# A change to a kernel

A Trainium2 kernel in Tile. Each change is traced through the code before it is run; then its result is given, and at the end why.

## The inputs

The reference program's inputs, by name, type and shape:

~~~text
x: float32 [4, 256, 256]
fside_BxSxS_0: float32 [4, 256, 256]
cond_512: float32 [4, 64]
L0_cond_w: float32 [256]
L0_cond_u: float32 [256]
L0_attn_w_qkv: float32 [256, 8192]
L0_attn_w_z: float32 [256, 4096]
L0_attn_w_b: float32 [256, 32]
L0_attn_w_a: float32 [256, 32]
L0_attn_conv_w: float32 [8192, 4]
L0_attn_dt_bias: float32 [32]
L0_attn_a_log: float32 [32]
L0_attn_norm_w: float32 [128]
L0_attn_w_out: float32 [4096, 256]
L0_cond2_w: float32 [256]
L0_cond2_u: float32 [256]
L0_ffn_gate_w: float32 [64, 256]
L0_ffn_gate_bias: float32 [64]
L0_ffn_w1: float32 [64, 64, 256]
L0_ffn_w2: float32 [64, 256, 64]
L0_ffn_shared_up: float32 [256, 256]
L0_ffn_shared_down: float32 [256, 256]
L1_cond_w: float32 [256]
L1_cond_u: float32 [256]
L1_attn_W_in: float32 [1024, 256]
L1_attn_conv_w: float32 [512, 512]
L1_attn_W_x: float32 [160, 512]
L1_attn_W_dt: float32 [512, 128]
L1_attn_b_dt: float32 [512]
L1_attn_D: float32 [512]
L1_attn_W_out: float32 [256, 512]
L1_cond2_w: float32 [256]
L1_cond2_u: float32 [256]
L1_ffn_w_router: float32 [256, 8]
L1_ffn_w_fc: float32 [8, 256, 256]
L1_ffn_w_proj: float32 [8, 256, 256]
~~~

## The kernel

This version passes the check below. Parts that the changes do not touch are left out, as marked.

~~~python
from contextlib import ExitStack
import numpy as np
import concourse.bass as bass
import concourse.tile as tile
from concourse import mybir
from concourse._compat import with_exitstack
F32 = mybir.dt.float32
AF = mybir.ActivationFunctionType
ALU = mybir.AluOpType
AX = mybir.AxisListType
PSUM = bass.MemoryType.PSUM
P = 128
B, T, C = 4, 256, 256
NTOK = B * T
NH = 16
BIG = 3.0e38
KM, LT, IDENT, SL = range(4)
def _constants():
# ... lines 19 to 22 left out
    m[:, LT] = r <= c
# ... lines 24 to 32 stand in the diff
    return np.ascontiguousarray(np.broadcast_to(m[None], (P, 8, 8)))
# ... lines 34 to 38 left out
def _all(a):
    return np.ascontiguousarray(np.broadcast_to(a[None], (P, *a.shape)))
def _lay_out(i):
# ... lines 42 to 48 stand in the diff
    wu = [i[f"{n}_{v}"] for n in ("L0_cond", "L0_cond2", "L1_cond", "L1_cond2") for v in "wu"]
    d["wu"] = np.ascontiguousarray(np.stack(wu).reshape(4, 2, 2, P).transpose(3, 0, 1, 2))
# ... lines 51 to 58 left out
    wz = _rows(i["L0_attn_w_z"]).reshape(P, 2, NH, 256)
    d["wz"] = np.ascontiguousarray(wz.transpose(2, 0, 1, 3))
    wo = i["L0_attn_w_out"].reshape(NH, 2, P, C)
# ... lines 62 to 84 left out
def _over(ap, axis, n):
    ap = ap.unsqueeze(axis)
    shape = list(ap.shape)
    shape[axis] = n
    return ap.to_broadcast(shape)
# ... lines 90 to 100 left out
            setattr(self, name, Ordered(tc, getattr(tc.nc, name)))
# ... lines 102 to 108 stand in the diff
            self.slots.made += 1
    def __call__(self):
        if self.tile is None:
            self.tile = self.pool.tile(
                self.shape, F32, name=self.name, tag=self.tag, bufs=self.bufs
            )
# ... lines 115 to 131 stand in the diff
        o.before, o.after, o.bufs = set(), [], []
        o.order = n = len(self.ops)
        for accesses, write in ((r, False), (w, True)):
            for at in accesses:
                buf, parts = at if isinstance(at, tuple) else (at, None)
                for other, its, wrote in buf.history:
                    if (write or wrote) and (parts is None or its is None or parts & its):
                        o.before.add(other)
                if write and parts is None:
                    buf.history.clear()
# ... lines 142 to 152 stand in the diff
    def urgency(self):
        latest = [0.0] * len(self.ops)
        for o in reversed(self.ops):
            ends = [latest[i] - self.hop(o, self.ops[i]) for i in o.after]
            if o.due is not None:
                ends.append(o.due)
            latest[o.order] = min(ends) - o.cost
        return latest
    def place(self, o):
        t = 0.0
        for buf in o.bufs:
            if buf.placed:
                continue
            slots, spare = buf.slots, 0
# ... lines 167 to 169 left out
            else:
# ... lines 171 to 188 stand in the diff
                rest.pop()
            self.base = latest[rest[-1]]
            for e, ops in waiting.items():
                starts = []
                for o in ops:
                    place = self.place(o)
# ... lines 195 to 210 left out
                    if at <= first
# ... lines 212 to 254 stand in the diff
    return 0.16 + 0.00104 * n
def _pool(n):
    return 0.1 + 0.0023 * n
# ... lines 258 to 283 stand in the diff
        R = self.buf([P, 32, 32], "Rt", 1)
# ... lines 285 to 358 stand in the diff
                            u.wo()[:, v, cc * P : cc * P + P],
                            u.oT()[:, v, :],
# ... lines 361 to 378 stand in the diff
            "SP",
            0.1,
            lambda: p.e.sync.dma_start(out=to(), in_=p.t[name][self.h]),
            [],
            [to],
            late=3.0,
        )
        return to
    def four(self, x, n):
        return x[self.s][:, n, 2 * self.h : 2 * self.h + 2, :].rearrange("p v b -> p (v b)")
    def problems(self, ps, lhsT, rhs, transpose=False):
        e = self.p.e
        for q in range(4):
            o = ps()[:, q * P : q * P + P]
            if transpose:
                e.tensor.transpose(o, lhsT(q), rhs(q))
            else:
                e.tensor.matmul(o, lhsT(q), rhs(q), start=True, stop=True)
    def convolved(self, w, at, ci, name):
# ... lines 398 to 404 stand in the diff
                    ps(),
                    w()[:, k, at * P : at * P + P],
                    p.act[s][:, k, :],
                    start=k == 0,
                    stop=k == 1,
# ... lines 410 to 416 stand in the diff
            lambda: e.scalar.activation(acc(), psv(), AF.Copy, scale=p.convw[:, ci, 3:4]),
# ... lines 418 to 420 left out
        for d in (1, 2, 3):
            def tap(d=d):
                to = acc()[:, :, d:]
# ... lines 424 to 433 left out
    def products(self):
        p, s, h = self.p, self.s, self.h
        e, op = p.e, p.tape.op
# ... lines 437 to 443 stand in the diff
                def emit(n=n, j=j, acc=acc):
                    e.scalar.activation(
                        kq[n]()[:, :, j, :], acc()[:, :, n * P : n * P + P], AF.Silu
                    )
                op("ACT", _act(256), emit, [acc], [(kq[n], {j})], table="silu")
# ... lines 449 to 455 stand in the diff
                    e.tensor.matmul(
                        ps()[:, b * 256 : b * 256 + 256],
                        kq[n]()[:, b, 0, :],
                        kq[n]()[:, b].rearrange("p j d -> p (j d)"),
# ... lines 460 to 466 stand in the diff
                    ps().rearrange("p (b j d) -> p b j d", b=2, j=2),
                    _over(p.consts[:, KM : LT + 1, :], 1, 2),
                    ALU.mult,
                )
# ... lines 471 to 477 stand in the diff
                for n in range(2):
# ... lines 479 to 485 stand in the diff
                        self.k_tok(), ps()[:, :256].rearrange("p (b d) -> p b d", b=2)
                    )
                op("ACT", _act(256), keep, [ps], [self.k_tok])
            def squares(j=j, ps=ps):
                for q in range(4):
                    e.scalar.activation(
# ... lines 492 to 494 left out
                        accum_out=sums()[:, j, q : q + 1],
# ... lines 496 to 507 stand in the diff
        )
# ... lines 509 to 515 left out
        def weights():
            tt(c(), p.beta[s][:, :, 2 * h : 2 * h + 2, :], _over(ki(), 2, 2), ALU.mult)
# ... lines 518 to 524 stand in the diff
                self.four(p.decE, 0),
                ALU.mult,
# ... lines 527 to 530 left out
        op(
# ... lines 532 to 535 left out
            [self.kn],
        )
# ... lines 538 to 548 stand in the diff
            op("POOL", 1.05, steps, [gate], [slg])
            op(
                "PE",
                _mm(128, 4),
                lambda ps=ps, slg=slg: self.problems(
                    ps, lambda q: slg()[:, q, :], lambda q: p.const(LT)
# ... lines 555 to 560 stand in the diff
                _act(512),
                lambda ps=ps, dec=dec: e.scalar.activation(
# ... lines 563 to 566 left out
                table="exp",
# ... lines 568 to 572 left out
            for j in range(2):
                def masked(n=n, j=j, dec=dec, at=at):
                    to = self.rows(n) if j == 0 else at()
                    tt(
                        to.rearrange("p (v b) d -> p v b d", v=2),
                        dec().rearrange("p (v b) d -> p v b d", v=2),
                        _over(kqm[n]()[:, j], 1, 2),
# ... lines 580 to 586 stand in the diff
    def rows(self, n):
        at = 8 * self.place + 4 * n
        return self.group.X()[:, at : at + 4, :]
    def values(self):
        p, h = self.p, self.h
        e, op = p.e, p.tape.op
        w = self.load("wv")
        self.vo = self.buf([P, 2, 2, 2, P], "vo", 2)
        for v in range(2):
            acc = self.convolved(w, v, 2 * NH + 2 * h + v, f"v{v}")
            op(
                "ACT",
                _act(512),
                lambda acc=acc: e.scalar.activation(acc(), acc(), AF.Silu),
                [],
                [acc],
                table="silu",
            )
            ps = p.ps(f"vt{v}_{self.tag}")
            def turn(acc=acc, ps=ps):
                for n in range(2):
                    for b in range(2):
                        at = (2 * n + b) * P
# ... lines 610 to 616 stand in the diff
                    self.vo()[:, :, v],
                    ps().rearrange("p (n b d) -> p n b d", n=2, b=2),
                    norms.to_broadcast([P, 2, 2, P]),
                    ALU.mult,
                )
            op("DVE", _dve(512), scaled, [ps, self.kn], [(self.vo, {(0, v), (1, v)})])
    def inverse(self):
# ... lines 624 to 630 stand in the diff
            for q in range(8):
                e.tensor.matmul(
                    out[_quarter(i, n), q * n : q * n + n],
                    lhsT[:, q, :],
                    rhs[:, q, :],
                    start=True,
                    stop=True,
                )
        def got(ps, i, n=32):
            return ps()[_quarter(i, n), : 8 * n].rearrange("p (q d) -> p q d", d=n)
        copies = {
            "DVE": (_dve, lambda to, x: e.vector.tensor_copy(to, x)),
# ... lines 643 to 647 left out
        U = self.buf([P, 8, 32], "U", 2)
        for k in range(2):
            i, j = 2 * k, 2 * k + 1
            ps = p.ps(f"lu{k}_{self.tag}")
            op(
                "PE",
                _mm(32, 8),
                lambda i=i, j=j, ps=ps: product(
                    ps(), j, X(i, j), group.Tc()[_quarter(i), at, :]
# ... lines 657 to 662 stand in the diff
            i, j = 2 * k, 2 * k + 1
            ps = p.ps(f"lx{k}_{self.tag}")
# ... lines 665 to 671 left out
            if k == 0:
                op(
                    "DVE",
# ... lines 675 to 693 stand in the diff
        op(
            "PE",
# ... lines 696 to 700 left out
        to = (group.X, self.parts(blocks=[(0, 2)]))
        evict("ACT", 512, lambda: group.X()[:64, at, 64:], ps, 0, 64, to)
    def outputs(self):
        p, s = self.p, self.s
        e, op = p.e, p.tape.op
        vo, kq, gate = self.vo, self.kq[1], p.gateb[s]
        wz = self.load("wz")
        cost = _mm(128, 4)
        def v3(ps):
            return ps().rearrange("p (q d) -> p q d", d=P)
        def vob(n):
            return vo()[:, n].rearrange("p v b d -> p (v b) d")
        def vop(n):
# ... lines 714 to 733 stand in the diff
        def decayed():
            w = self.dc().rearrange("p (v b) -> p v b", v=2).unsqueeze(3)
            e.gpsimd.tensor_tensor(
                kd(), _over(self.k_tok(), 1, 2), w.to_broadcast([P, 2, 2, P]), ALU.mult
# ... lines 738 to 747 stand in the diff
            lambda q: self.attnT[0]()[:, q, :],
            lambda q: vn0()[:, q, :],
# ... lines 750 to 752 left out
        ps = product(
            "ks",
            lambda q: kq()[:, q % 2, 0, :],
# ... lines 756 to 786 stand in the diff
                    for k in range(2):
                        e.tensor.matmul(
                            ps()[:, b * 256 : b * 256 + 256],
                            p.tokens(4 * s + 2 * b + n)[:, k, :],
                            wz()[:, k, :],
# ... lines 792 to 806 stand in the diff
            lambda q: vn1()[:, q, :],
            [self.attnT[1], vn1],
# ... lines 809 to 816 left out
    def normed(self):
        p = self.p
# ... lines 819 to 825 stand in the diff
            def o(n=n):
                return vo()[:, n].rearrange("p v b d -> p (v b) d")
# ... lines 828 to 835 left out
            def root(n=n, rs=rs, flat=flat):
                tt(rs(), rs(), _over(self.eo()[:, 2 * n : 2 * n + 2], 1, 2), ALU.add)
                tt(flat(), flat(), p.neghalf[:, :4], ALU.pow)
# ... lines 839 to 856 stand in the diff
        for v in range(2):
            ps = p.ps(f"ot{v}_{self.tag}")
            def turn(v=v, ps=ps):
                for b in range(2):
                    for n in range(2):
                        at = (2 * b + n) * P
# ... lines 863 to 869 stand in the diff
                lambda v=v, ps=ps: e.scalar.activation(
                    self.oT()[:, v, :], ps(), AF.Copy, scale=p.normw
                ),
# ... lines 873 to 879 stand in the diff
        nc = self.nc
        keep = self.keep = ctx.enter_context(tc.tile_pool(name="keep", bufs=1))
        def load(name, engine=None):
            src = t[name]
            to = keep.tile(list(src.shape), F32, name=f"sb_{name}", tag=name)
            (engine or nc.sync).dma_start(out=to, in_=src)
            return to
# ... lines 887 to 894 left out
        self.xT = [loaded("xT", 0, nc.scalar)]
        self.wba = load("wba", nc.scalar)
        self.dta = load("dta", nc.scalar)
# ... lines 898 to 904 stand in the diff
        self.neghalf = keep.tile([P, 8], F32, name="neghalf", tag="neghalf")
# ... lines 906 to 908 left out
        self.eps = keep.tile([P, 2, 4], F32, name="eps", tag="eps")
# ... lines 910 to 925 stand in the diff
    def buf(self, pool, shape, tag, name, bufs):
        return Buf(self.tape, pool, shape, tag, f"{tag}_{name}", bufs)
# ... lines 928 to 934 stand in the diff
        return self.consts[:, at, :]
    def cond_scalars(self):
        nc, keep = self.nc, self.keep
# ... lines 938 to 951 left out
    def ratio_piece(self, c, cc, b, tape=None):
        s, at = b // 2, b % 2 * T
# ... lines 954 to 956 left out
        else:
# ... lines 958 to 966 stand in the diff
            return Buf(tape, self.scr, [P, T], n, f"{n}_{c}_{cc}_{b}", 1)
        ek, ekv, euk, dv = new("ek"), new("ekv"), new("euk"), new("dv")
        v, tt, act = e.vector, e.gpsimd.tensor_tensor, e.scalar.activation
        op("DVE", 0.5, lambda: v.tensor_scalar_min(ek(), f, 30.0), [], [ek], port=True)
# ... lines 971 to 1009 left out
        op("DVE", 0.5, lambda: v.tensor_scalar_max(den(), den(), 1e-8), [], [den], port=True)
# ... lines 1011 to 1027 left out
    def ratio_pieces(self, c, halves=(0, 1)):
        return [(c, cc, 2 * s + b) for s in halves for b in range(2) for cc in range(2)]
    def conditioned(self, c, s, tape=None):
        direct = tape is None
        if direct:
            tape, e = Now(), self.nc
        else:
# ... lines 1035 to 1048 stand in the diff
        keep, scr, e, tape = self.keep, self.scr, self.e, self.tape
        v, act = e.vector, e.scalar.activation
        shape = [P, 2, 32, 2]
        gate = self.gateb[s]
# ... lines 1053 to 1059 left out
        ps = self.ps(f"gates{s}")
# ... lines 1061 to 1075 left out
        def sigmoid():
            for t in range(4):
                act(self.beta[s][:, t % 2, :, t // 2], psv()[:, t, 0, :], AF.Sigmoid)
# ... lines 1079 to 1081 left out
        tape.op("ACT", 0.9, sigmoid, [ps], [gate], table="sigmoid")
# ... lines 1083 to 1089 stand in the diff
            v.scalar_tensor_tensor(ee(), yf, -1.0, yf, ALU.mult, ALU.min)
# ... lines 1091 to 1116 left out
        sums = self.ps(f"decay{s}")
# ... lines 1118 to 1133 left out
    def attention(self):
        tc = self.tc
        self.g, self.beta, self.eG, self.decE, self.eGn = {}, {}, {}, {}, {}
        with ExitStack() as es:
            self.psum = es.enter_context(tc.tile_pool(name="psum", bufs=1, space=PSUM))
            self.up = es.enter_context(tc.tile_pool(name="up", bufs=1))
            for s in range(2):
                for piece in self.ratio_pieces(0, (s,)):
# ... lines 1142 to 1148 stand in the diff
            self.tape.run()
    def linear(self, ps, wT, at, rhs, start=True, stop=True):
        k_n = rhs.shape[1]
        for k in range(k_n):
# ... lines 1153 to 1172 left out
        ps = pool.tile([P, 512], F32, name="logits", tag="tr")
# ... lines 1174 to 1195 left out
        for (cc, half), ps in acc.items():
# ... lines 1197 to 1209 left out
    def experts64(self, between):
        nc, tc, t = self.nc, self.tc, self.t
        with ExitStack() as es:
            fp = es.enter_context(tc.tile_pool(name="fp", bufs=1))
            wp = es.enter_context(tc.tile_pool(name="fw", bufs=3))
# ... lines 1215 to 1217 left out
            def load(name):
                to = fp.tile(list(t[name].shape), F32, name=f"sb_{name}", tag=name)
                nc.sync.dma_start(out=to, in_=t[name])
                return to
# ... lines 1222 to 1308 left out
    def gated_mix(self):
        nc, tc, t = self.nc, self.tc, self.t
        with ExitStack() as es:
            wp = es.enter_context(tc.tile_pool(name="gm", bufs=1))
            psp = es.enter_context(tc.tile_pool(name="gmps", bufs=4, space=PSUM))
            def load(name):
                to = wp.tile(list(t[name].shape), F32, name=f"sb_{name}", tag=name)
                nc.sync.dma_start(out=to, in_=t[name])
                return to
# ... lines 1318 to 1323 left out
                    ps = psp.tile([P, 512], F32, name=f"in{m}{half}", tag="ps")
# ... lines 1325 to 1332 left out
                    ps = psp.tile([P, 512], F32, name=f"mix{m}{half}", tag="ps")
# ... lines 1334 to 1339 left out
                    ps = psp.tile([P, 512], F32, name=f"out{cc}{half}", tag="ps")
                    self.linear(ps, woutT, cc, zs[:, :, cols])
                    self.add_to_x({(cc, half): ps})
    def experts8(self):
        nc, tc, t = self.nc, self.tc, self.t
        with ExitStack() as es:
            fp = es.enter_context(tc.tile_pool(name="ep", bufs=1))
            wp = es.enter_context(tc.tile_pool(name="ew", bufs=3))
# ... lines 1348 to 1394 left out
    def spread(self, c, at, step, halves=(0, 1)):
# ... lines 1396 to 1399 left out
@with_exitstack
# ... lines 1401 to 1406 stand in the diff
# ... lines 1407 to 1429 left out
~~~

## The check

Each version is built for the chip and then run in the instruction-level simulator with its race detector on. The run must end, and the outputs must be finite and agree with the reference within bounds. A version can fail by a data race, a semaphore race, a deadlock, NaN or inf, wrong values, a read of memory that it has not written, or a refusal by the build. The simulator fills memory that was never written with NaN and refuses most reads of bytes that still belong to an earlier tile. Tile gives a tile its slot at its first write; tiles of one tag take their slots in the order in which the code first writes them, while other ready work may be reordered; a deadlock over slots is found when the kernel is built. The race detector takes semaphore waits and drains, with what follows from them, as order. Queue order serves between TensorE's matmuls and transposes, except in the row-tile case below; on another engine it does not order a compute instruction's write after an earlier compute instruction's read, whatever the distance. It also counts as data races, when nothing orders them, two engines on one PSUM bank and 32-partition quadrant, reads included; two matmuls from different row tiles of one tiling mode into one bank and quadrant; and two Pool instructions in which different Q7 cores both read or both write the same 16 partitions, the cores being counted from each operand's start partition. A wait on an engine's compute instruction covers its earlier compute instructions. Most reads of SBUF or PSUM bytes last written under another tensor's name are refused, padding included.

## Change 1, to the kernel above

~~~diff
--- before.py
+++ after.py
@@ -24,9 +24,6 @@
     m[:, IDENT] = r == c
     m[:, SL] = r > c
     return m
-def _rows_of_eye():
-    eye = np.eye(32, dtype=np.float32).reshape(16, 2, 32).swapaxes(0, 1)
-    return np.ascontiguousarray(np.tile(eye, (P // 2, 1, 1)).reshape(P, 512))
 def _lower8():
     g = np.arange(8)
     m = (g[None, :] < g[:, None]).astype(np.float32)
@@ -42,7 +39,6 @@
     d = {}
     d["consts"] = _constants()
     d["lower8"] = _lower8()
-    d["eye"] = _rows_of_eye()
     d["xT"] = _halves(_rows(i["x"].reshape(NTOK, C).T))
     d["fT"] = _halves(_rows(i["fside_BxSxS_0"].reshape(NTOK, C).T))
     d["cond"] = _all(i["cond_512"])
@@ -102,7 +98,7 @@
 class Buf:
     def __init__(self, tape, pool, shape, tag, name, bufs, tile=None):
         self.pool, self.shape, self.tag, self.name, self.bufs = pool, shape, tag, name, bufs
-        self.tile, self.history, self.left, self.placed = tile, [], 0, False
+        self.tile, self.history, self.uses = tile, [], 0
         if bufs is not None:
             self.slots = tape.slots.setdefault(tag, Slots(bufs))
             self.turn = self.slots.made
@@ -115,17 +111,17 @@
         return self.tile
 class Slots:
     def __init__(self, bufs):
-        self.free, self.made, self.turn, self.in_turn = [0.0] * bufs, 0, 0, True
+        self.count, self.made, self.in_turn = bufs, 0, True
 class Op:
     __slots__ = (
-        "engine cost late emit before after waits bufs port table due start ready order"
+        "engine cost late emit before after waits bufs new room port table due start end ready order"
     ).split()
 class Tape:
     ENGINES = ("PE", "DVE", "ACT", "POOL", "SP")
     HOP = 0.2
     def __init__(self):
         self.ops, self.slots = [], {}
-    def op(self, engine, cost, emit, r=(), w=(), port=False, table=None, due=None, late=0.0):
+    def op(self, engine, cost, emit, r=(), w=(), port=False, table=None, due=None, late=0.0, to=None):
         o = Op()
         o.engine, o.cost, o.emit, o.late, o.table, o.due = engine, cost, emit, late, table, due
         o.port = port or engine == "POOL"
@@ -142,11 +138,13 @@
                 buf.history.append((n, parts, write))
                 if buf.bufs is not None and buf not in o.bufs:
                     o.bufs.append(buf)
-                    buf.left += 1
+                    buf.uses += 1
+        if to is not None and to not in o.bufs:
+            o.bufs.append(to)
+            to.uses += 1
         o.before.discard(n)
         for i in o.before:
             self.ops[i].after.append(n)
-        o.waits, o.ready, o.start = len(o.before), 0.0, None
         self.ops.append(o)
     def hop(self, a, b):
         return a.late + (self.HOP if a.engine != b.engine else 0.0)
@@ -171,18 +169,23 @@
                 spare = int(min((self.latest[o.order] - self.base) / SPARE, 2.0))
             if len(slots.free) <= spare:
                 return None
-            t = max(t, sorted(slots.free)[spare])
+            t = max(t, sorted(slots.free)[spare][0])
         return t
-    def run(self):
-        latest = self.latest = self.urgency()
+    def plan(self, latest):
+        self.latest = latest
         rest = sorted(range(len(latest)), key=latest.__getitem__, reverse=True)
         free = dict.fromkeys(self.ENGINES, 0.0)
         port, table = 0.0, None
         waiting = {e: [] for e in self.ENGINES}
+        for slots in self.slots.values():
+            slots.free, slots.turn = [(0.0, -1)] * slots.count, 0
         for o in self.ops:
+            o.waits, o.ready, o.start, o.room = len(o.before), 0.0, None, []
+            for buf in o.bufs:
+                buf.left, buf.placed = buf.uses, False
             if not o.waits:
                 waiting[o.engine].append(o)
-        todo = len(self.ops)
+        todo, last = len(self.ops), 0.0
         while todo:
             best = None
             while self.ops[rest[-1]].start is not None:
@@ -212,43 +215,71 @@
                 )
                 best = (most[2], self.ops[most[1]])
             if best is None:
-                raise RuntimeError("no operation can start")
+                return None
             at, o = best
             todo -= 1
             waiting[o.engine].remove(o)
             o.start, end = at, at + o.cost
+            o.new = [buf for buf in o.bufs if not buf.placed]
             if o.table not in (None, table):
                 table = o.table
                 end += LOAD
+            o.end = end
+            last = max(last, end)
             free[o.engine] = end
             if o.port:
                 port = max(port, end)
-            for buf in o.bufs:
-                if not buf.placed:
-                    buf.placed = True
-                    buf.slots.free.remove(min(buf.slots.free))
-                    buf.slots.turn += 1
+            for buf in o.new:
+                buf.placed = True
+                _, was = slot = min(buf.slots.free)
+                buf.slots.free.remove(slot)
+                buf.slots.turn += 1
+                if was >= 0:
+                    o.room.append(was)
             for buf in o.bufs:
                 buf.left -= 1
                 if not buf.left:
-                    buf.slots.free.append(end + o.late + self.HOP)
+                    buf.slots.free.append((end + o.late + self.HOP, o.order))
             for i in o.after:
                 other = self.ops[i]
                 other.waits -= 1
                 other.ready = max(other.ready, end + self.hop(o, other))
                 if not other.waits:
                     waiting[other.engine].append(other)
-        for o in sorted(self.ops, key=lambda o: (o.start, o.order)):
-            o.emit()
+        return last
+    def pushed(self, last):
+        ends = [last] * len(self.ops)
+        latest = [0.0] * len(self.ops)
+        nexts = dict.fromkeys(self.ENGINES, last)
+        for o in sorted(self.ops, key=lambda o: (o.end, o.order), reverse=True):
+            end = min(ends[o.order], nexts[o.engine])
+            at = latest[o.order] = nexts[o.engine] = end - (o.end - o.start)
+            for i in o.before:
+                ends[i] = min(ends[i], at - self.hop(self.ops[i], o))
+            for i in o.room:
+                ends[i] = min(ends[i], at - self.ops[i].late - self.HOP)
+        return latest
+    def run(self):
+        latest, plans = self.urgency(), []
+        for n in range(ROUNDS):
+            last = self.plan(latest)
+            if last is None:
+                break
+            plans.append((last, n, [(o.start, o.order, o.new) for o in self.ops]))
+            latest = self.pushed(last)
+        for _, n, new in sorted(min(plans)[2], key=lambda x: x[:2]):
+            for buf in new:
+                buf()
+            self.ops[n].emit()
 class Now:
     def __init__(self):
         self.slots = {}
     def op(self, engine, cost, emit, *_, **__):
         emit()
-SWITCH, LOAD, SPARE = 6.0, 1.3, 40.0
-UNIT = 40.0
+ROUNDS, SWITCH, LOAD, SPARE, AHEAD, EACH = 6, 6.0, 1.3, 1000.0, 125.0, 20.0
+UNIT = 33.0
 def _mm(n, count=1):
-    return count * {512: 0.86, 256: 0.43, 128: 0.222, 64: 0.17, 32: 0.08}[n]
+    return count * {512: 0.86, 256: 0.43, 128: 0.222, 64: 0.2, 32: 0.112}[n]
 def _act(n):
     return 0.2 + 0.00078 * n
 def _dve(n):
@@ -258,26 +289,30 @@
 def _quarter(i, n=32):
     return slice(n * i, n * i + n)
 class Group:
+    SIZE = 4
     def __init__(self, p, s, g):
-        self.p, self.tag = p, f"{s}_{g}"
-        self.units = [Unit(p, s, 2 * g + i, self, i) for i in range(2)]
-        self.X = self.buf([P, 16, P], "X", 2)
-        self.Tc = self.buf([P, 16, 32], "Tc", 2)
-        self.T64 = p.T64[g % 2]
-        self.due = (s * NH // 2 + g + 1) * 2 * UNIT
-    def buf(self, shape, tag, bufs, pool=None):
-        return self.p.buf(pool or self.p.up, shape, tag, self.tag, bufs)
+        self.p, self.s, self.tag = p, s, f"{s}_{g}"
+        self.units = [Unit(p, s, self.SIZE * g + i, self, i) for i in range(self.SIZE)]
+        self.X = self.buf([P, 32, P], "X", 2)
+        self.Tc = self.buf([P, 32, 32], "Tc", 1)
+        self.T64 = p.T64
+        self.start = (s * NH + self.SIZE * g) * UNIT
+    def buf(self, shape, tag, bufs, pool=None, name=""):
+        return self.p.buf(pool or self.p.up, shape, tag, name + self.tag, bufs)
     def declare(self):
         for u in self.units:
             u.products()
         self.small_inverses()
-        for u in self.units:
-            u.values()
-            u.inverse()
-            u.outputs()
-        for u in self.units:
-            u.normed()
-        self.project()
+        for i in range(0, self.SIZE, 2):
+            two = self.units[i : i + 2]
+            self.diagonals(i)
+            for u in two:
+                u.values()
+                u.inverse()
+                u.outputs()
+            for u in two:
+                u.normed()
+            self.project(two, self.start + (i + 2) * UNIT)
     def small_inverses(self):
         p = self.p
         e, op = p.e, p.tape.op
@@ -285,74 +320,83 @@
         for m in range(4):
             def emit(m=m):
                 at = _quarter(m)
-                block = self.X()[at, :, at].rearrange("p q i -> p i q")
-                e.vector.transpose(R()[at], _over(block, 3, 2))
+                e.vector.transpose(R()[at], self.X()[at, :, at].rearrange("p q i -> p i q"))
             op("DVE", _dve(1024), emit, [self.X], [(R, {m})])
-        X = self.buf([P, 16, 32], "xs", 1, p.psum)
+        X = self.buf([P, 32, 32], "xs", 1, p.psum)
         op(
             "ACT",
-            _act(512),
-            lambda: e.scalar.copy(X().rearrange("p c i -> p (c i)"), p.eye),
+            _act(1024),
+            lambda: e.scalar.copy(X(), R().rearrange("p i j -> p j i")),
+            [R],
+            [X],
+        )
+        for j in range(1, 31):
+            i = 31 - j
+            prod = self.buf([P, 256], "prod", 2)
+            def emit(j=j, i=i, prod=prod):
+                part = prod()[:, : j * i].rearrange("p (c i) -> p c i", i=i)
+                e.vector.tensor_tensor(
+                    part,
+                    X()[:, :j, j : j + 1].to_broadcast([P, j, i]),
+                    _over(R()[:, j + 1 :, j], 1, j),
+                    ALU.mult,
+                )
+                to = X()[:, :j, j + 1 :]
+                e.vector.tensor_tensor(to, to, part, ALU.add)
+            op("DVE", 2 * _dve(j * i), emit, [R], [X, prod])
+        op(
+            "DVE",
+            0.2,
+            lambda: e.vector.memset(X().rearrange("p c i -> p (c i)")[:, ::33], 1.0),
             [],
             [X],
         )
-        for j in range(31):
-            c, i = j // 2 + 1, 31 - j
-            prod = self.buf([P, 136], "prod", 3)
-            def emit(j=j, c=c, i=i, prod=prod):
-                part = prod()[:, : c * i].rearrange("p (c i) -> p c i", i=i)
-                e.vector.tensor_tensor(
-                    part,
-                    X()[:, :c, j : j + 1].to_broadcast([P, c, i]),
-                    _over(R()[:, j + 1 :, j], 1, c),
-                    ALU.mult,
-                )
-                to = X()[:, :c, j + 1 :]
-                e.vector.tensor_tensor(to, to, part, ALU.add)
-            op("DVE", 2 * _dve(c * i), emit, [R], [X, prod])
-        Xc = self.buf([P, 16, 32], "Xc", 1)
+        Xc = self.buf([P, 32, 32], "Rt", 1, name="c")
         op(
             "DVE",
-            _dve(512),
+            _dve(1024),
+            lambda: e.vector.transpose(self.Tc().rearrange("p q c -> p c q"), X()),
+            [X],
+            [self.Tc],
+        )
+        op(
+            "DVE",
+            _dve(1024),
             lambda: e.vector.transpose(
-                self.Tc().rearrange("p q (c t) -> p c q t", t=2), X()
+                Xc().rearrange("p q i -> p i q"), X().rearrange("p c i -> p i c")
             ),
             [X],
-            [self.Tc],
-        )
-        op(
-            "DVE",
-            _dve(512),
-            lambda: e.vector.transpose(
-                Xc().rearrange("p q c -> p (q c)"), self.Tc().rearrange("p q c -> p (q c)")
-            ),
-            [self.Tc],
             [Xc],
         )
         for m in (1, 0, 3, 2):
             at = _quarter(m)
-            if m < 2:
-                op(
-                    "ACT",
-                    _act(512),
-                    lambda at=at: e.scalar.copy(self.T64[0][at, :, at], self.Tc()[at]),
-                    [self.Tc],
-                    [(self.T64[1], {(i, m, m) for i in range(2)})],
-                )
             op(
                 "ACT",
-                _act(512),
+                _act(1024),
                 lambda at=at: e.scalar.copy(self.X()[at, :, at], Xc()[at]),
                 [Xc],
-                [(self.X, {(i, n, m, m) for i in range(2) for n in range(2)})],
-            )
-    def project(self):
-        p, s = self.p, self.units[0].s
+                [(self.X, {(i, n, m, m) for i in range(self.SIZE) for n in range(2)})],
+            )
+    def diagonals(self, i):
+        p = self.p
+        for m in (1, 0):
+            at = _quarter(m)
+            p.tape.op(
+                "ACT",
+                _act(512),
+                lambda at=at: p.e.scalar.copy(
+                    self.T64[0][at, :, at], self.Tc()[at, 8 * i : 8 * i + 16, :]
+                ),
+                [self.Tc],
+                [(self.T64[1], {(j % 2, m, m) for j in (i, i + 1)})],
+            )
+    def project(self, units, due):
+        p, s = self.p, self.s
         e, op = p.e, p.tape.op
         for cc in range(2):
-            ps = p.ps(f"wo{cc}_{self.tag}")
+            ps = p.ps(f"wo{cc}_{units[0].tag}")
             def emit(cc=cc, ps=ps):
-                for i, u in enumerate(self.units):
+                for i, u in enumerate(units):
                     for v in range(2):
                         e.tensor.matmul(
                             ps(),
@@ -361,18 +405,18 @@
                             start=i == 0 and v == 0,
                             stop=i == 1 and v == 1,
                         )
-            op("PE", _mm(512, 4), emit, [x for u in self.units for x in (u.wo, u.oT)], [ps])
+            op("PE", _mm(512, 4), emit, [x for u in units for x in (u.wo, u.oT)], [ps])
             def add(cc=cc, ps=ps):
                 to = p.xT[s][:, cc, :]
                 e.vector.tensor_tensor(to, to, ps(), ALU.add)
-            op("DVE", _dve(512), add, [ps], [(p.xTb[s], {cc})], due=self.due)
+            op("DVE", _dve(512), add, [ps], [(p.xTb[s], {cc})], due=due)
 class Unit:
     def __init__(self, p, s, h, group, place):
         self.p, self.s, self.h, self.group, self.place = p, s, h, group, place
         self.tag = f"{h}_{s}"
     def buf(self, shape, tag, bufs, pool=None, name=None):
         return self.p.buf(pool or self.p.up, shape, tag, f"{name or ''}{self.tag}", bufs)
-    def load(self, name, bufs=2):
+    def load(self, name, bufs=1):
         p = self.p
         to = self.buf([P, 2, 256], name, bufs)
         p.tape.op(
@@ -398,7 +442,7 @@
         p, s = self.p, self.s
         e, op = p.e, p.tape.op
         ps = p.ps(f"cv{name}_{self.tag}")
-        acc = self.buf([P, 2, T], "acc", 4, name=name)
+        acc = self.buf([P, 2, T], "acc" + name[0], {"q": 1, "k": 2, "v": 1}[name[0]], name=name)
         def product():
             for k in range(2):
                 e.tensor.matmul(
@@ -410,7 +454,7 @@
                 )
         def psv():
             return ps().rearrange("p (b t) -> p b t", b=2)
-        op("PE", _mm(512, 2), product, [w, p.actb[s]], [ps])
+        op("PE", _mm(512, 2), product, [w, p.actb[s]], [ps], to=acc)
         op(
             "ACT",
             0.69,
@@ -437,7 +481,7 @@
         ident = p.const(IDENT)
         gate = p.gateb[s]
         w = self.load("wqk")
-        kq = self.kq = [self.buf([P, 2, 2, P], "kq0", 2), self.buf([P, 2, 2, P], "kq1", 3)]
+        kq = self.kq = [self.buf([P, 2, 2, P], "kq0", 2), self.buf([P, 2, 2, P], "kq1", 6)]
         for j, at in ((1, 0), (0, 1)):
             acc = self.convolved(w, at, at * NH + h, "qk"[j == 0])
             for n in range(2):
@@ -449,7 +493,7 @@
         kqm = []
         for n in range(2):
             ps = p.ps(f"gram{n}_{self.tag}")
-            m = self.buf([P, 2, 2, P], "kqm", 4, name=n)
+            m = self.buf([P, 2, 2, P], "kqm", 3, name=n)
             kqm.append(m)
             def gram(n=n, ps=ps):
                 for b in range(2):
@@ -460,7 +504,7 @@
                         start=True,
                         stop=True,
                     )
-            op("PE", _mm(256, 2), gram, [kq[n]], [ps])
+            op("PE", _mm(256, 2), gram, [kq[n]], [ps], to=m)
             def masked(m=m, ps=ps):
                 e.vector.tensor_tensor(
                     m().rearrange("p j b d -> p b j d"),
@@ -471,7 +515,7 @@
             op("DVE", _dve(512), masked, [ps], [m])
         sums = self.buf([P, 2, 4], "sums", 3)
         junk = self.buf([P, P], "junk", 2)
-        self.k_tok = self.buf([P, 2, P], "k_tok", 4)
+        self.k_tok = self.buf([P, 2, P], "k_tok", 6)
         for j in range(2):
             ps = p.ps(f"kt{j}_{self.tag}")
             def turn(j=j, ps=ps):
@@ -479,7 +523,8 @@
                     for b in range(2):
                         at = (2 * n + b) * P
                         e.tensor.transpose(ps()[:, at : at + P], kq[n]()[:, b, j, :], ident)
-            op("PE", 0.44, turn, [(kq[0], {j}), (kq[1], {j})], [ps])
+            to = self.k_tok if j == 0 else sums
+            op("PE", 0.44, turn, [(kq[0], {j}), (kq[1], {j})], [ps], to=to)
             if j == 0:
                 def keep(ps=ps):
                     e.scalar.copy(
@@ -496,12 +541,12 @@
                     )
             op("ACT", 1.95, squares, [ps], [junk, (sums, {j})])
         k2, ki = self.buf([P, 4], "k2", 3), self.buf([P, 2, 2], "ki", 3)
-        c = self.c = self.buf([P, 2, 2, 2], "c", 5)
-        self.kn, self.eo, self.dc = (self.buf([P, 4], x, 5) for x in ("kn", "eo", "dc"))
+        c = self.c = self.buf([P, 2, 2, 2], "c", 7)
+        self.kn, self.eo, self.dc = (self.buf([P, 4], x, 7) for x in ("kn", "eo", "dc"))
         tt = e.gpsimd.tensor_tensor
         op(
             "POOL",
-            0.15,
+            0.2,
             lambda: tt(k2(), sums()[:, 0, :], p.eps[:, 0, :], ALU.add),
             [(sums, {0})],
             [k2],
@@ -518,7 +563,7 @@
         op("POOL", 0.2, weights, [ki, gate], [c])
         op(
             "POOL",
-            0.15,
+            0.2,
             lambda: tt(
                 self.dc(),
                 c()[:, 0].rearrange("p v b -> p (v b)"),
@@ -538,11 +583,11 @@
         def small():
             tt(self.eo(), sums()[:, 1, :], p.eps[:, 0, :], ALU.add)
             tt(self.eo(), self.eo(), p.eps[:, 1, :], ALU.mult)
-        op("POOL", 0.3, small, [(sums, {1})], [self.eo])
+        op("POOL", 0.4, small, [(sums, {1})], [self.eo])
         self.attnT = {}
         for n in range(2):
             slg, dec = self.buf([P, 4, P], "slg", 1, name=n), self.buf([P, 4, P], "dec", 2, name=n)
-            at = self.attnT[n] = self.buf([P, 4, P], "attnT", 6, name=n)
+            at = self.attnT[n] = self.buf([P, 4, P], "attnT", 12, name=n)
             ps = p.ps(f"dec{n}_{self.tag}")
             def steps(n=n, slg=slg):
                 tt(slg(), _over(p.const(SL), 1, 4), _over(self.four(p.g, n), 2, P), ALU.mult)
@@ -555,6 +600,7 @@
                 ),
                 [slg],
                 [ps],
+                to=dec,
             )
             op(
                 "ACT",
@@ -580,7 +626,8 @@
                         ALU.mult,
                     )
                 out = (self.group.X, self.parts(n)) if j == 0 else at
-                op("POOL", 1.28, masked, [dec, kqm[n]], [out])
+                due = self.group.start - AHEAD + self.place * EACH if j == 0 else None
+                op("POOL", 1.28, masked, [dec, kqm[n]], [out], due=due)
     BLOCKS = [(0, 0), (1, 1), (2, 2), (3, 3), (0, 1), (2, 3), (0, 2)]
     def parts(self, *ns, blocks=None):
         return {(self.place, n, *b) for n in ns or (0, 1) for b in blocks or self.BLOCKS}
@@ -610,7 +657,7 @@
                         e.tensor.transpose(
                             ps()[:, at : at + P], acc()[:, b, n * P : n * P + P], p.const(IDENT)
                         )
-            op("PE", 0.44, turn, [acc], [ps])
+            op("PE", 0.44, turn, [acc], [ps], to=self.vo)
             def scaled(v=v, ps=ps):
                 norms = self.kn().rearrange("p (n b) -> p n b", n=2).unsqueeze(3)
                 e.vector.tensor_tensor(
@@ -624,7 +671,8 @@
         p, group = self.p, self.group
         e, op = p.e, p.tape.op
         at = slice(8 * self.place, 8 * self.place + 8)
-        T64 = group.T64[0][:, at, :]
+        two = self.place % 2
+        T64 = group.T64[0][:, 8 * two : 8 * two + 8, :]
         def X(i, j):
             return group.X()[_quarter(i), at, _quarter(j)]
         def product(out, i, lhsT, rhs, n=32):
@@ -657,6 +705,7 @@
                 ),
                 [(group.X, self.parts(blocks=[(i, j)])), group.Tc],
                 [ps],
+                to=U,
             )
             evict(("DVE", "ACT")[k], 256, lambda j=j: U()[_quarter(j)], ps, j, 32, (U, {k}))
         for k in range(2):
@@ -675,19 +724,20 @@
                     _dve(256),
                     lambda ps=ps: e.vector.transpose(T64[32:64, :, :32], got(ps, 0)),
                     [ps],
-                    [(group.T64[1], {(self.place, 1, 0)})],
+                    [(group.T64[1], {(two, 1, 0)})],
                 )
             to = (group.X, self.parts(blocks=[(i, j)]))
             evict(("DVE", "ACT")[k], 256, lambda i=i, j=j: X(i, j), ps, i, 32, to)
         U64 = self.buf([P, 8, 64], "U64", 1)
         ps = p.ps(f"lu64_{self.tag}")
-        halves = {(self.place, i, j) for i, j in ((0, 0), (1, 1), (1, 0))}
+        halves = {(two, i, j) for i, j in ((0, 0), (1, 1), (1, 0))}
         op(
             "PE",
             _mm(64, 8),
             lambda ps=ps: product(ps(), 1, group.X()[:64, at, 64:], T64, 64),
             [(group.X, self.parts(blocks=[(0, 2)])), (group.T64[1], halves)],
             [ps],
+            to=U64,
         )
         evict("DVE", 512, lambda: U64()[64:], ps, 1, 64, U64)
         ps = p.ps(f"lx64_{self.tag}")
@@ -714,20 +764,21 @@
             return (vo, {(n, 0), (n, 1)})
         def four(tag, bufs, name=None):
             return self.buf([P, 4, P], tag, bufs, name=name)
-        def product(name, lhsT, rhs, r):
+        def product(name, lhsT, rhs, r, to=None):
             ps = p.ps(f"{name}_{self.tag}")
-            op("PE", cost, lambda: self.problems(ps, lhsT, rhs), r, [ps])
+            op("PE", cost, lambda: self.problems(ps, lhsT, rhs), r, [ps], to=to)
             return ps
         def copied(to, ps, w):
             op("ACT", _act(512), lambda: e.scalar.copy(to(), v3(ps)), [ps], [w])
         def new_values(n, rhs, r):
+            vn = four("vn", 2, n)
             ps = product(
                 f"vn{n}",
                 lambda q: self.rows(n)[:, q, :],
                 lambda q: rhs()[:, q, :],
                 [(self.group.X, self.parts(n)), r],
-            )
-            vn = four("vn", 2, n)
+                vn,
+            )
             copied(vn, ps, vn)
             return vn
         kd = self.buf([P, 2, 2, P], "kd", 1)
@@ -738,10 +789,10 @@
             )
         op("POOL", 1.05, decayed, [self.k_tok, self.dc], [kd])
         vn0 = new_values(0, lambda: vob(0), vop(0))
+        state = four("state", 1)
         ps = product(
-            "st", lambda q: kd()[:, q // 2, q % 2, :], lambda q: vn0()[:, q, :], [kd, vn0]
-        )
-        state = four("state", 1)
+            "st", lambda q: kd()[:, q // 2, q % 2, :], lambda q: vn0()[:, q, :], [kd, vn0], state
+        )
         copied(state, ps, state)
         ps = product(
             "at0",
@@ -756,31 +807,33 @@
             lambda q: state()[:, q, :],
             [(kq, {0}), state],
         )
-        rest = four("rest", 1)
         def without(ps=ps):
             negated = self.four(p.eGn, 1)
             for q in range(4):
                 e.vector.scalar_tensor_tensor(
-                    rest()[:, q, :],
+                    vob(1)[:, q, :],
                     ps()[:, q * P : q * P + P],
                     negated[:, q : q + 1],
                     vob(1)[:, q, :],
                     ALU.mult,
                     ALU.add,
                 )
-        op("DVE", 4 * 0.34, without, [ps, vop(1), gate], [rest])
+        op("DVE", 4 * 0.34, without, [ps, gate], [vop(1)])
+        qs = four("qs", 1)
         ps = product(
             "qs",
             lambda q: kq()[:, q % 2, 1, :],
             lambda q: state()[:, q, :],
             [(kq, {1}), state],
-        )
-        qs = four("qs", 1)
+            qs,
+        )
         def grown(ps=ps):
             e.vector.tensor_tensor(qs(), v3(ps), _over(self.four(p.eG, 1), 2, P), ALU.mult)
         op("DVE", _dve(512), grown, [ps, gate], [qs])
-        zs = self.zs = self.buf([P, 2, 2, 2, P], "zs", 2)
+        self.zs = []
         for n in range(2):
+            zs = self.buf([P, 2, 2, P], "zs", 3, name=n)
+            self.zs.append(zs)
             ps = p.ps(f"z{n}_{self.tag}")
             def gated(n=n, ps=ps):
                 for b in range(2):
@@ -792,15 +845,15 @@
                             start=k == 0,
                             stop=k == 1,
                         )
-            op("PE", _mm(256, 4), gated, [wz, p.actb[s]], [ps])
-            def silu(n=n, ps=ps):
+            op("PE", _mm(256, 4), gated, [wz, p.actb[s]], [ps], to=zs)
+            def silu(zs=zs, ps=ps):
                 e.scalar.activation(
-                    zs()[:, n].rearrange("p v b d -> p b v d"),
+                    zs().rearrange("p v b d -> p b v d"),
                     ps().rearrange("p (b v d) -> p b v d", b=2, v=2),
                     AF.Silu,
                 )
-            op("ACT", _act(512), silu, [ps], [(zs, {n})], table="silu")
-        vn1 = new_values(1, rest, rest)
+            op("ACT", _act(512), silu, [ps], [zs], table="silu")
+        vn1 = new_values(1, lambda: vob(1), vop(1))
         ps = product(
             "at1",
             lambda q: self.attnT[1]()[:, q, :],
@@ -819,7 +872,7 @@
         e, op = p.e, p.tape.op
         vo, zs = self.vo, self.zs
         tt = e.gpsimd.tensor_tensor
-        junk = self.buf([P, P], "junk", 2, name="o")
+        junk = self.buf([P, P], "junko", 1)
         for n in range(2):
             part = (vo, {(n, 0), (n, 1)})
             rs = self.buf([P, 2, 2], "rs", 3, name=n)
@@ -839,18 +892,18 @@
             op("POOL", 1.2, root, [self.eo], [rs])
             op(
                 "POOL",
-                1.0,
+                1.08,
                 lambda o=o, flat=flat: tt(o(), o(), _over(flat(), 2, P), ALU.mult),
                 [rs],
                 [part],
             )
             op(
                 "POOL",
-                1.2,
+                1.3,
                 lambda n=n, o=o: tt(
-                    o(), o(), zs()[:, n].rearrange("p v b d -> p (v b) d"), ALU.mult
+                    o(), o(), zs[n]().rearrange("p v b d -> p (v b) d"), ALU.mult
                 ),
-                [(zs, {n})],
+                [zs[n]],
                 [part],
             )
         self.oT = self.buf([P, 2, 512], "oT", 2)
@@ -863,7 +916,7 @@
                         e.tensor.transpose(
                             ps()[:, at : at + P], vo()[:, n, v, b, :], p.const(IDENT)
                         )
-            op("PE", 0.44, turn, [(vo, {(0, v), (1, v)})], [ps])
+            op("PE", 0.44, turn, [(vo, {(0, v), (1, v)})], [ps], to=self.oT)
             op(
                 "ACT",
                 0.69,
@@ -873,7 +926,7 @@
                 [ps],
                 [(self.oT, {v})],
             )
-        self.wo = self.load("wo")
+        self.wo = self.load("wo", 2)
 class Program:
     def __init__(self, ctx, tc, t):
         self.ctx, self.tc, self.nc, self.t = ctx, tc, tc.nc, t
@@ -898,7 +951,6 @@
         self.consts = load("consts")
         self.convw = load("convw")
         self.normw = load("normw", nc.scalar)
-        self.eye = load("eye", nc.scalar)
         self.fT.append(loaded("fT", 1, nc.sync))
         self.xT.append(loaded("xT", 1, nc.scalar))
         self.act = {}
@@ -910,16 +962,15 @@
         nc.vector.memset(self.eps[:, 0, :], 1e-6)
         nc.vector.memset(self.eps[:, 1, :], 1e-6 * P * P)
         nc.vector.tensor_scalar_mul(self.normw, self.normw, float(P) ** 0.5)
-        self.T64 = [keep.tile([64, 16, 64], F32, name=f"T64{i}", tag=f"T64{i}") for i in range(2)]
-        for to in self.T64:
-            nc.gpsimd.memset(to, 0.0)
+        self.T64 = keep.tile([64, 16, 64], F32, name="T64", tag="T64")
+        nc.gpsimd.memset(self.T64, 0.0)
         self.tape = Tape()
         self.e = Engines(tc)
-        self.T64 = [(to, self.stays(f"T64{i}")) for i, to in enumerate(self.T64)]
+        self.T64 = (self.T64, self.stays("T64"))
         self.xTb, self.actb, self.gateb = (
             [self.stays(f"{n}{s}") for s in range(2)] for n in ("xT", "act", "gates")
         )
-        self.ratio_pool = ctx.enter_context(tc.tile_pool(name="ratio", bufs=4))
+        self.ratio_pool = ctx.enter_context(tc.tile_pool(name="ratio", bufs=3))
         self.scr = ctx.enter_context(tc.tile_pool(name="scr", bufs=1))
         self.ratios = {}
         self.cond_scalars()
@@ -928,7 +979,7 @@
     def stays(self, name):
         return Buf(self.tape, None, None, None, name, None)
     def ps(self, name):
-        ps = Buf(self.tape, self.psum, [P, 512], "ps", f"ps_{name}", 7)
+        ps = Buf(self.tape, self.psum, [P, 512], "ps", f"ps_{name}", 6)
         ps.slots.in_turn = False
         return ps
     def const(self, at):
@@ -958,9 +1009,10 @@
             e = self.e
         op = tape.op
         if (c, s) not in self.ratios:
-            self.ratios[c, s] = Buf(
-                tape, self.ratio_pool, [P, 2, 512], "ratio", f"ratio{c}{s}", 4
-            )
+            pool, tag, n = (
+                (self.ratio_pool, "ratio", 3) if c < 2 else (self.late_pool, "late", 4)
+            )
+            self.ratios[c, s] = Buf(tape, pool, [P, 2, 512], tag, f"ratio{c}{s}", n)
         ratio = self.ratios[c, s]
         f = self.fT[s][:, cc, at : at + T]
         def new(n):
@@ -1035,14 +1087,16 @@
             e = self.e
         ratio = self.ratios[c, s]
         for cc in range(2):
-            sig = Buf(tape, self.scr, [P, 512], "sig", f"sig{c}{s}{cc}", 1)
-            def sigmoid(cc=cc, sig=sig):
-                e.scalar.activation(sig(), self.xT[s][:, cc, :], AF.Sigmoid)
-            def product(cc=cc, sig=sig):
-                act = self.act[s] = ratio()
-                e.vector.tensor_tensor(act[:, cc, :], act[:, cc, :], sig(), ALU.mult)
-            tape.op("ACT", 0.6, sigmoid, [(self.xTb[s], {cc})], [sig], table="sigmoid")
-            tape.op("DVE", 1.0, product, [sig], [ratio, self.actb[s]], port=True)
+            for b in range(2):
+                at = slice(b * T, b * T + T)
+                sig = Buf(tape, self.scr, [P, T], ("fwn", "bwn")[b], f"sig{c}{s}{cc}{b}", 1)
+                def sigmoid(cc=cc, at=at, sig=sig):
+                    e.scalar.activation(sig(), self.xT[s][:, cc, at], AF.Sigmoid)
+                def product(cc=cc, at=at, sig=sig):
+                    act = self.act[s] = ratio()
+                    e.vector.tensor_tensor(act[:, cc, at], act[:, cc, at], sig(), ALU.mult)
+                tape.op("ACT", 0.4, sigmoid, [(self.xTb[s], {cc})], [sig], table="sigmoid")
+                tape.op("DVE", 0.5, product, [sig], [ratio, self.actb[s]], port=True)
     def tokens(self, t):
         return self.act[t // 4][:, :, t % 4 * P : t % 4 * P + P]
     def gates(self, s):
@@ -1083,7 +1137,7 @@
         tape.op("DVE", 0.8, shifted, [ps], [gate])
         yf = flat(y)
         ee, w, d, z = (
-            Buf(tape, scr, [P, 128], n, f"{n}{s}", 1) for n in ("sp_e", "sp_w", "sp_d", "sp_z")
+            Buf(tape, scr, [P, 128], n, f"sp_{n}{s}", 1) for n in ("ek", "ekv", "euk", "dv")
         )
         na = keep.tile([P, 32], F32, name=f"na{s}", tag=f"na{s}")
         def first():
@@ -1142,7 +1196,7 @@
                     self.ratio_piece(*piece, self.tape)
                 self.conditioned(0, s, self.tape)
                 self.gates(s)
-                for g in range(NH // 2):
+                for g in range(NH // Group.SIZE):
                     Group(self, s, g).declare()
             for piece in self.ratio_pieces(1):
                 self.ratio_piece(*piece, self.tape)
@@ -1401,6 +1455,7 @@
 def program(ctx: ExitStack, tc: tile.TileContext, t, out):
     p = Program(ctx, tc, t)
     p.attention()
+    p.late_pool = ctx.enter_context(tc.tile_pool(name="late", bufs=4))
     for half in range(2):
         p.conditioned(1, half)
     p.experts64({**p.spread(2, 1, 1), **p.spread(3, 12, 2)})
~~~

### Trace

1. The diff, hunk by hunk.
 - Host: the `eye` input is dropped.
 - Tape: `uses`, `to=`, repeated `plan`, `pushed`, `run` taking the best of up to 6 plans; `Slots.free` holds (time, op) pairs; cost constants change.
 - `Group`: 4 units, X [P,32,P], Tc [P,32,32] with one slot, one `T64`.
 - `small_inverses`: seeded from R, `xs` [P,32,32] in PSUM, 30 trips, a diagonal memset, Xc under tag `Rt`. `diagonals` is new, and `project` works per pair.
 - Program: `ps` 7→6, tag `ratio` 4→3, a `late` tag for c≥2, sig under `fwn`/`bwn`, the sp buffers under `ek..dv`.

2. PSUM banks. `xs` is 32·32·4 = 4096 B, two banks. `ps` has 6 slots of 2048 B. The sum is 8 banks, as 7+1 was before. Closed.

3. Is the new recurrence right? R[q,i,j] is the block's element (partition j, column i). The copy `R().rearrange("p i j -> p j i")` gives X[c,i] = R[i,c]. Trip j adds X[c,j]·R[i,j] for c<j, i>j.
 - j=1: c=0 only, i=30 elements, product 30. j=15: 15·16 = 240. j=30: 30·1.
 - The largest product, 240, fits `prod` [P,256].
 - That is T[i,c] = R[i,c] + Σ R[i,j]T[j,c] over c<j<i. The unit term of the old identity is now the seed.
 - The memset `[::33]` covers 0, 33, …, 1023, which is 32 diagonal entries.
 - Entries with i<c stay zero only if mask `KM` is triangular; its line is left out.
 - VectorE writes fp32 to PSUM, which is legal.

4. Transposes. `Tc` receives [i, q, c] = T[i,c], and `Xc` receives [c, q, i] = T[i,c], the lhsT form. R and Xc share tag `Rt` with one slot. R's last reader is trip j=30, and Xc is written after the memset and the Tc transpose. X in PSUM, not R, feeds Xc. Closed.

5. `T64`: group rows 8i..8i+16 of Tc go into all 16 places, and a unit reads `8 * two`. The parts `(j % 2, m, m)` and `halves` match, so a second pair's copy is ordered after the first pair's readers. The upper-right 32×32 keeps its zero memset. Closed.

6. Can the bank tag `ps` wedge with destinations? Each PE producer now takes `to=` (acc, m, k_tok, sums, dec, vo, U, U64, vn, state, qs, zs, oT) with its bank, so most evictions need not wait for a slot. For `zs`, 3 slots serve 4 halves in a pair. The fourth waits for unit 0's `normed` n=0, which reads only unit 0's vo, eo and zs. No cycle there. `kq1` 6, `attnT` 12 and the scalars at 7 all exceed a group's need of 4, 8 and 4.

7. Plan bookkeeping. `left` and `placed` are reset from `uses` each round, and `o.new` is a fresh list. `min(plans)` compares (last, n, …) with n unique. Tile creation calls `buf()` for `new`, possibly before the first write, but the planned slot is held from that earlier time, so the emission is no tighter than the plan. This holds for a buffer only if the tape knows all of its readers.

8. Which buffers have readers the tape does not count? `ratio` does. `conditioned` sets `act = self.act[s] = ratio()`, so the ratio tile is itself the activation. The printed readers are `p.act[s][:, k, :]` in `convolved` and `p.tokens(...)` in `gated`. Their op lists name `[w, p.actb[s]]` and `[wz, p.actb[s]]`. `actb` is a `stays` buffer with `bufs` None, so it adds nothing to the ratio's `uses`.
 - The tape's last counted use of ratio(0,0) is therefore the last `product` in `conditioned(0, 0)`, with `[sig], [ratio, self.actb[s]]`.
 - After it `left` is 0 and the slot goes back to `free`.

9. Does that matter with the new count? Tiles under `ratio` made on the tape, in order: (0,0), (0,1), (1,0), (1,1). The first three come from `ratio_pieces(0, (s,))` for both s and from `ratio_pieces(1)`, and the last also from `ratio_pieces(1)`. With 4 slots nothing was reused during `attention`, so the undercount was harmless. With 3, ratio(1,1) takes the slot that the tape believes ratio(0,0) left, soon after `conditioned(0, 0)`.
 - The real tile (0,0) lives until the last s=0 unit's convolutions and gates. That is unit 15, due near 16·33 = 528 µs in the plan.

10. Would the (1,1) pieces be planned after that anyway? They depend on no unit's result. They need only their `scr` tags and turns, behind the earlier pieces, `conditioned(0,1)` and `gates(1)`, all of which can also run early. The plan starts an operation when its engine is idle; low urgency only yields to more urgent work. Twelve pieces of 0.5 µs-scale operations fit easily in the gaps of 528 µs, for instance while the first group's products keep DVE lightly used. The due values and lines 195 to 210 are left out, so this is likely rather than certain.

11. What follows when the write of (1,1) is emitted before the later s=0 units? Tile tracks the true accessors, so the slot is released only after every convolution that reads (0,0). The first write of (1,1) waits for that. The engines go through `Ordered(tc, ...)`, whose name says that emission order is kept per engine; its body is left out. The later s=0 operations on the writer's engine (masks, taps, evictions) then stand behind the waiting write, while the release waits for convolutions that need those operations. That is a cycle over slots, found at build.
 - It is not a race or stale data: the release keeps the old bytes until they are read.

12. Remaining places. `without` now writes `vob(1)` in place with in1 equal to the output at the same addresses, and `new_values(1, lambda: vob(1), vop(1))` reads it; the parts agree. `late_pool` is opened after `attention` and before the `spread` pieces of c=2,3 use it. sp buffers [P,128] under the `ek` tags fit the larger [P,T] slot. SBUF growth is roughly 37 KiB against 28 KiB released; the total cannot be formed because `keep` and `scr` sizes are partly left out.

13. Weighing. The arithmetic, banks and parts close. One fault stands: the `ratio` tag cut to 3 while four tiles are made in `attention` and the tape does not count the activations' readers. It is met at build, as a slot cycle. The residual doubt is whether hidden scheduling lines hold the (1,1) pieces until the first half is done; SBUF space is a smaller doubt. A deadlock is expected.

Verdict before the run: it deadlocks (chance of passing: 27 in 100).

### Result

The version deadlocked.

~~~text
DeadlockException: Deadlock detected!
Tile ratio11_5583 (needed by I-5584, InstTensorScalarPtr from kernel.py::92) is waiting for a slot of tag 'ratio' of pool 'ratio' (bufs=3); all of that tag's slots are held by ratio00_176, ratio01_1319, ratio10_4412.
Tile wqk_4_1_5682 (needed by I-5683, InstDMACopy from kernel.py::92) is waiting for a slot of tag 'wqk' of pool 'up' (bufs=1); all of that tag's slots are held by wqk_3_1_5179.
If the tiles on a line above must be live at the same time, raise bufs= for their tag or give some of them another tag.
  line 1480, in kernel: with tile.TileContext(nc) as tc:
~~~

## Trying a fix

Steps 8 to 11 found this fault: the tile written by I-5584, ratio11_5583, waits for ratio00_176, whose readers in `convolved` and `gated` the tape never counted. The second line's wqk_4_1_5682, behind wqk_3_1_5179, is likely fallout. Naming the ratio at both reads keeps three slots.

~~~diff
--- before.py
+++ after.py
@@ -455,5 +455,5 @@
         def psv():
             return ps().rearrange("p (b t) -> p b t", b=2)
-        op("PE", _mm(512, 2), product, [w, p.actb[s]], [ps], to=acc)
+        op("PE", _mm(512, 2), product, [w, p.actb[s], p.ratios[0, s]], [ps], to=acc)
         op(
             "ACT",
@@ -846,5 +846,5 @@
                             stop=k == 1,
                         )
-            op("PE", _mm(256, 4), gated, [wz, p.actb[s]], [ps], to=zs)
+            op("PE", _mm(256, 4), gated, [wz, p.actb[s], p.ratios[0, s]], [ps], to=zs)
             def silu(zs=zs, ps=ps):
                 e.scalar.activation(
~~~

`uses` of ratio 0,0 now covers every convolution and gate product of the first half, so the plan cannot place ratio 1,1 before the last of them. Both entries of `ratios` exist before their units are declared, and no memory is added. The reads inside `gates` are left out, but likely precede those uses. The main risk is a second fault that the deadlock hid, such as a wrong value. Chance of passing: 80 in 100.

The patched version deadlocked.

~~~text
DeadlockException: Deadlock detected!
Tile ratio11_5583 (needed by I-5584, InstTensorScalarPtr from kernel.py::92) is waiting for a slot of tag 'ratio' of pool 'ratio' (bufs=3); all of that tag's slots are held by ratio00_176, ratio01_1319, ratio10_4412.
Tile wqk_4_1_5682 (needed by I-5683, InstDMACopy from kernel.py::92) is waiting for a slot of tag 'wqk' of pool 'up' (bufs=1); all of that tag's slots are held by wqk_3_1_5179.
If the tiles on a line above must be live at the same time, raise bufs= for their tag or give some of them another tag.
  line 1480, in kernel: with tile.TileContext(nc) as tc:
~~~

### A second try, on top of the first

The first patch fell short: every name and number of the message is unchanged. Counting the reads in `convolved` and `gated` therefore did not move ratio11_5583, and those uncounted reads do not explain its place. I-5584 still finds ratio00_176, ratio01_1319 and ratio10_4412 holding all 3 slots; I-5683, which needs wqk_4_1_5682, waits for wqk_3_1_5179. Some use that keeps ratio00_176 live likely rests on left-out lines. `attention` makes four ratio tiles, for c=0 and c=1 with two halves each, and the change cut their slots from 4 to 3. This repair lets ratio11_5583 be written without any release, so both printed counts return to 4. A slot is 2·512·4 = 4096 B; two fewer `attnT` slots of 2048 B pay for it, and 10 still exceed a group's 8.

~~~diff
--- before.py
+++ after.py
@@ -588,5 +588,5 @@
         for n in range(2):
             slg, dec = self.buf([P, 4, P], "slg", 1, name=n), self.buf([P, 4, P], "dec", 2, name=n)
-            at = self.attnT[n] = self.buf([P, 4, P], "attnT", 12, name=n)
+            at = self.attnT[n] = self.buf([P, 4, P], "attnT", 10, name=n)
             ps = p.ps(f"dec{n}_{self.tag}")
             def steps(n=n, slg=slg):
@@ -971,5 +971,5 @@
             [self.stays(f"{n}{s}") for s in range(2)] for n in ("xT", "act", "gates")
         )
-        self.ratio_pool = ctx.enter_context(tc.tile_pool(name="ratio", bufs=3))
+        self.ratio_pool = ctx.enter_context(tc.tile_pool(name="ratio", bufs=4))
         self.scr = ctx.enter_context(tc.tile_pool(name="scr", bufs=1))
         self.ratios = {}
@@ -1011,5 +1011,5 @@
         if (c, s) not in self.ratios:
             pool, tag, n = (
-                (self.ratio_pool, "ratio", 3) if c < 2 else (self.late_pool, "late", 4)
+                (self.ratio_pool, "ratio", 4) if c < 2 else (self.late_pool, "late", 4)
             )
             self.ratios[c, s] = Buf(tape, pool, [P, 2, 512], tag, f"ratio{c}{s}", n)
~~~

Four tiles under `ratio` meet four slots, so none of them can wait for a slot, whichever use holds the first. Space during `attention` stays as in the failing version, since 4096 B are added and 4096 B released. After it, the ratio and late pools hold 4096 B more than in that version, against weights that are partly left out. The main risks are SBUF space after `attention`, and a later slot cycle or wrong value. Chance of passing: 70 in 100.

The patched version passed the check.

The pass confirms that four slots for four tiles remove the wait; the patched version was not run on a chip. It removes the wait and gives up the cut `ratio` slot and two `attnT` slots, an exchange not tested apart. The tape still does not count the readers of ratio (1,0), which is harmless while each tile has its own slot. "Those uncounted reads do not explain its place" is too strong: left uncounted they were enough to allow it, and ratio (1,0) was enough as well. "Some use" on left-out lines was a guess: the printed first-half readers suffice. Another mend is to count those and hold (1,0) past `self.tape.run()`.

## Why change 1 failed

Where a tag has fewer slots than tiles, a slot may be planned as free only when every reader of its tile is counted on the buffer that owns it, those after the tape included. Two groups of missing readers matter here. The first try counted one, the reads in `convolved` and `gated`, which were named only under `p.actb[s]`, a `stays` buffer with no slots.

The other belongs to ratio (1,0). On the tape only its pieces use it; `p.conditioned(1, half)` reads it after `self.tape.run()`. Its `left` reaches 0 after the last piece, and with the first patch on, the plan can hand that slot to ratio (1,1). Either omission alone lets the plan see a free slot for ratio (1,1), which is why counting the first-half reads left the message as it was.

Tile counts the real accessors. At that write all three tiles are live, the oldest because convolutions or gate products of the first half are emitted later. Before the change each of the four tiles had its own slot in `attention`, so neither omission mattered.

On a chip. The build stops while the instructions are being ordered, so no program exists and nothing reaches a chip.

The trace in hindsight. The forecast was right. Steps 8 and 9 decided it: uncounted readers, then four tiles in three slots. They named only ratio (0,0), and the first try failed on ratio (1,0), whose readers come after the tape; its forecast that "the plan cannot place ratio 1,1 before the last of them" was therefore false. Step 10 rested on left-out lines and was marked likely; the deadlock bears out that the piece came before the last readers of the first half. It did not go in early, though: `ratio11_5583` is numbered after `wqk_3_1_5179`, the load of unit 3 of the second half, so it was not placed soon after `conditioned(0, 0)` or among the first group's products. The doubt over space in `attention` is settled by the pass, since the patched version holds the same total there. Step 6's "Each PE producer now takes `to=`" is too broad: the `ks` product and the one in `project` take none, harmlessly, since their results go into `vo` and `xT`, which need no new slot. Step 11's `Ordered` was read from its name.

To carry over. When a change cuts the slots of a tag below the number of its tiles, in a kernel that plans its own order, check that every reader of those tiles is counted on the buffer that owns the slot, and not on a stand-in buffer without slots, and that a tile read after the planned part is held to its end.
